# A change to a kernel

A Trainium2 kernel in raw Bass. Each change is traced through the code before it is run; then its result is given, and at the end why.

## The inputs

From the reference program:

~~~python
kernel_name = 'mk_conv_attn_hybrid_d4_conv_nhwc384_r4_16881e'
~~~

The reference program's inputs, by name, type and shape:

~~~text
x: float32 [16, 16, 16, 96]
L0_conv_ln1_w: float32 [96]
L0_conv_ln1_b: float32 [96]
L0_conv_qkv_w: float32 [96, 288]
L0_conv_qkv_b: float32 [288]
L0_conv_proj_w: float32 [96, 96]
L0_conv_proj_b: float32 [96]
L0_conv_rpb_table: float32 [225, 12]
L0_conv_ln2_w: float32 [96]
L0_conv_ln2_b: float32 [96]
L0_conv_mlp_w1: float32 [96, 384]
L0_conv_mlp_b1: float32 [384]
L0_conv_mlp_w2: float32 [384, 96]
L0_conv_mlp_b2: float32 [96]
L1_conv_n1_g: float32 [96]
L1_conv_n1_b: float32 [96]
L1_conv_w_in: float32 [96, 192]
L1_conv_b_in: float32 [192]
L1_conv_k_conv: float32 [3, 3, 1, 192]
L1_conv_on_g: float32 [192]
L1_conv_on_b: float32 [192]
L1_conv_w_out: float32 [192, 96]
L1_conv_b_out: float32 [96]
L1_conv_n2_g: float32 [96]
L1_conv_n2_b: float32 [96]
L1_conv_w1: float32 [96, 384]
L1_conv_b1: float32 [384]
L1_conv_w2: float32 [384, 96]
L1_conv_b2: float32 [96]
L2_attn_Wqkv: float32 [96, 1152]
L2_attn_Wproj: float32 [384, 96]
L2_attn_bproj: float32 [96]
L2_ffn_W1: float32 [384, 96]
L2_ffn_b1: float32 [384]
L2_ffn_W2: float32 [96, 384]
L2_ffn_b2: float32 [96]
L3_attn_Wk: float32 [96, 96]
L3_attn_Wq: float32 [96, 96]
L3_attn_Wv: float32 [96, 96]
L3_attn_Wp: float32 [96, 96]
L3_attn_bp: float32 [96]
L3_ffn_gate_w: float32 [96, 4]
L3_ffn_gate_b: float32 [4]
L3_ffn_w1: float32 [4, 96, 384]
L3_ffn_b1: float32 [4, 384]
L3_ffn_w2: float32 [4, 384, 96]
L3_ffn_b2: float32 [4, 96]
~~~

## The kernel

This version passes the check below. Parts that the changes do not touch are left out, as marked.

~~~python
from contextlib import ExitStack
import numpy as np
import concourse.bass as bass
from concourse import mybir
F32 = mybir.dt.float32
BF16 = mybir.dt.bfloat16
ALU = mybir.AluOpType
ACT = mybir.ActivationFunctionType
AX = mybir.AxisListType
P = 128
IMAGES = 16
SIDE = 16
TOK = SIDE * SIDE
# ... lines 14 to 30 left out
GT = 2 * GIMG
# ... lines 32 to 50 left out
    def sb(self, name, shape, dt=F32, ctx=None):
        return (ctx or self.ctx).enter_context(self.nc.sbuf_tensor(name, shape, dt))
# ... lines 53 to 71 left out
def keep_warm(pe, k, out, times=1):
    n = out.shape[-1] // P
    for _ in range(times):
        pe.matmul(out.rearrange("p (a c) -> p a c", c=P), k.identb[:], k.causal[:, None, :].broadcast_to([P, n, P]),
                  start=True, stop=True, skip_group_check=True)
# ... lines 77 to 80 left out
def normalise(pool, k, s, n, count, y, bias, free, tiles=None):
# ... lines 82 to 91 left out
    after(pool, s["T"], free)
# ... lines 93 to 114 left out
        last = dve.bn_stats(k.stats[:, t, :], k.X[:, bass.ds(n * count + t, 1), :])
    last.then_inc(s["bn"], 1)
    alone(dve, k)
    dve.wait_ge(s["bn"], n + 1)
    for t in range(count):
        last = dve.bn_aggr(k.aggr[:, t, :], k.stats[:, t, :])
    last.then_inc(s["ag"], 1)
    dve.wait_ge(s["ag"], n + 1)
    dve.tensor_copy(tiles_of(k.MV, n * count, count), k.aggr[:, 0:count, :]).then_inc(s["mv"], 1)
def add_and_stats(dve, k, s, n, count, new, replace=False):
    add_new(dve, k, s, n, count, new, replace)
# ... lines 126 to 132 stand in the diff
    s = k.sems("set", "x0 x1 x2 x3 w wr pad ones bv bvwp bp cst bias bn ag mv")
    sb = k.sb
    k.X = sb("X", [P, TILES, C])
    k.MV = sb("MV", [P, TILES, 2])
    k.ident = sb("ident", [P, P])
    k.identb = sb("identb", [P, P], BF16)
    k.causal = sb("causal", [P, P], BF16)
    k.eps = sb("eps", [P, 8, 1])
    k.minus_half = sb("minus_half", [P, 8, 1])
# ... lines 142 to 147 left out
    k.hT = [sb(f"hT{i}", [C, 512]) for i in range(2)]
    loads, table_loads = [], []
    def weight(name, shape, src, dst=None):
        t = sb(name, shape)
        loads.append((t[:] if dst is None else dst(t), src))
        return t
    def column(name, src):
        return weight(name, [src.shape[0], 1], src[:, None])
    def row(name, src):
        return weight(name, [P, src.shape[0]], src[None, :].broadcast_to([P, src.shape[0]]))
    k.g1, k.b1 = column("w_g1", a["L0_conv_ln1_w"]), column("w_b1", a["L0_conv_ln1_b"])
    k.wqkv0 = weight("w_qkv0", [P, 3 * C], a["L0_conv_qkv_w"], lambda t: t[0:C, :])
# ... lines 160 to 163 left out
    k.wp0 = weight("w_p0", [C, C], a["L0_conv_proj_w"])
    bp0 = row("w_bp0", a["L0_conv_proj_b"])
    k.bp0 = sb("bp0", [P, C])
    k.headmask = weight("headmask", [C, H0 // 3], a["headmask"])
# ... lines 168 to 176 left out
    def mlp(p, g, b, w1, b1, w2, b2):
        return dict(g=column(p + "g", g), b=column(p + "b", b), w1=weight(p + "w1", [C, HID], w1),
                    b1=weight(p + "b1", [P, KH], b1.rearrange("(k p) -> p k", p=P)),
                    w2=weight(p + "w2", [P, KH, C], w2.rearrange("(k p) c -> p k c", p=P)), b2=row(p + "b2", b2))
    stage = weight("causal_f", [P, P], a["causal"])
# ... lines 182 to 187 left out
    k.win = weight("w_in", [C, CI], a["L1_conv_w_in"])
    k.bin = weight("b_in", [C, 2], a["L1_conv_b_in"].rearrange("(j p) -> p j", p=C))
# ... lines 190 to 192 left out
    k.ong = weight("on_g", [C, 2], a["L1_conv_on_g"].rearrange("(j p) -> p j", p=C))
    k.onb = weight("on_b", [C, 2], a["L1_conv_on_b"].rearrange("(j p) -> p j", p=C))
    k.wout = weight("w_out", [C, 2, C], a["L1_conv_w_out"].rearrange("(j p) c -> p j c", p=C))
    k.bout = row("b_out", a["L1_conv_b_out"])
    k.perm = weight("perm", [P, P], a["perm"])
    k.mixer = weight("mixer", [P, 2, TOK], a["mixer"].rearrange("(j p) t -> p j t", p=P))
# ... lines 199 to 202 left out
    for part, t in enumerate((k.wq2, k.wk2)):
        for p in range(PAIRS2):
            base = part * H2 * D2 + p * 2 * D2
            loads.append((t[:, p, :, 0:D2], a["L2_attn_Wqkv"][:, base:base + 2 * D2].rearrange("c (h d) -> c h d", h=2)))
    k.wv2 = weight("w_v2", [C, H2 * D2], a["L2_attn_Wqkv"][:, 2 * H2 * D2:3 * H2 * D2])
# ... lines 208 to 212 left out
    k.ones2 = weight("ones2", [P, 1], a["ones2"])
    k.bp2 = row("w_bp2", a["L2_attn_bproj"])
    k.fb1 = weight("f_b1", [P, KH], a["L2_ffn_b1"].rearrange("(k p) -> p k", p=P))
    k.fb2 = row("f_b2", a["L2_ffn_b2"])
    k.wqv3, k.wk3 = sb("w_qv3", [C, H3, 2 * D3]), sb("w_k3", [C, H3, 2 * D3])
    loads.append((k.wqv3[:, :, 0:D3], a["L3_attn_Wq"].rearrange("c (g d) -> c g d", d=D3)))
    loads.append((k.wqv3[:, :, D3:2 * D3], a["L3_attn_Wv"].rearrange("c (g d) -> c g d", d=D3)))
    loads.append((k.wk3[:, :, 0:D3], a["L3_attn_Wk"].rearrange("c (g d) -> c g d", d=D3)))
    k.wp3 = sb("w_p3", [P, H3, C])
# ... lines 222 to 228 stand in the diff
    k.ew1 = weight("e_w1", [C, EXPERTS, HID], a["L3_ffn_w1"].rearrange("e c h -> c e h"))
    k.eb1 = weight("e_b1", [P, EXPERTS, KH], a["L3_ffn_b1"].rearrange("e (k p) -> p e k", p=P))
    k.ew2 = weight("e_w2", [P, EXPERTS, KH, C], a["L3_ffn_w2"].rearrange("e (k p) c -> p e k c", p=P))
    k.eb2 = weight("e_b2", [P, EXPERTS, C], a["L3_ffn_b2"][None, :, :].broadcast_to([P, EXPERTS, C]))
    k.lower = weight("lower", [P, EXPERTS, EXPERTS], a["lower"][None, :, :].broadcast_to([P, EXPERTS, EXPERTS]))
    k.g76, k.g19 = HID // GROUPS, C // GROUPS
    k.less1, k.less2 = sb("f_less1", [k.g76, GROUPS, C]), sb("f_less2", [k.g19, GROUPS, HID])
    k.part = sb("f_part", [P, 2, GROUPS])
    k.mean = sb("f_mean", [P, 2, GROUPS])
    k.f1 = weight("f_w1", [k.g76, GROUPS, C], a["L2_ffn_W1"][0:GROUPS * k.g76, :].rearrange("(g o) c -> o g c", g=GROUPS))
    k.f2 = weight("f_w2", [k.g19, GROUPS, HID], a["L2_ffn_W2"][0:GROUPS * k.g19, :].rearrange("(g o) c -> o g c", g=GROUPS))
# ... lines 240 to 250 left out
    def gpsimd(pool):
# ... lines 252 to 261 left out
        yield
        pool.wait_ge(s["wr"], 16 * len(table_loads))
        pool.tensor_copy(k.bias0[:].rearrange("p h k -> p k h"), bias0r[:, ::-1, :]).then_inc(s["bias"], 1)
        yield
# ... lines 266 to 278 left out
    def vector(dve):
        dve.memset(k.wqkv0[C:P, :], 0.0).then_inc(s["pad"], 1)
        yield
# ... lines 282 to 285 left out
        yield
# ... lines 287 to 290 left out
        last = dve.bn_stats(k.stats[:, t, :], k.X[:, 2 * i + t, None, :])
# ... lines 292 to 294 left out
        last = dve.bn_aggr(k.aggr[:, t, :], k.stats[:, t, :])
# ... lines 296 to 299 left out
def window_attention(k, bank, begin):
    nc = k.nc
    s = k.sems("wa", LN_SEMS + "late init pad bq T hT qk q kx vp v sc add mx sub exp pt pte av rec a oT oTe pj")
    with ExitStack() as ctx:
        def sb(name, shape, dt=F32):
            return k.sb("wa_" + name, shape, dt, ctx)
# ... lines 306 to 316 left out
        rec = sb("rec", [P, H0 // 2, 2, 1])
        A = [sb(f"a{i}", [P, 2, C]) for i in range(2)]
        AT = sb("at", [C, TOK])
        scale = float(D0) ** -0.5
        with nc.Block() as block:
# ... lines 322 to 328 left out
            def _(pool):
                run = begin.gpsimd(pool)
                next(run)
                def norm(n):
                    pool.wait_ge(k.sem["set"]["mv"], n + 1)
                    if n == 0:
                        pool.wait_ge(k.sem["set"]["bp"], 1)
                    normalise(pool, k, s, n, 2, k.Y[n % 2][:, 0:2, :], k.bp0, n - 1, 0 if n == 0 else None)
                norm(0)
                pool.tensor_scalar(bqs[:], k.bq0[:], scale, 0.0, ALU.mult, ALU.add).then_inc(s["bq"], 1)
                norm(1)
                next(run)
                norm(2)
                for u in range(HALVES):
# ... lines 343 to 345 left out
                    if u % 2 == 0 and u // 2 + 3 < IMAGES:
                        norm(u // 2 + 3)
# ... lines 348 to 350 left out
            def _(pe):
                def tokens_t(n):
# ... lines 353 to 357 left out
                    last.then_inc(s["T"], 1)
                def queries_keys(n):
                    pe.wait_ge(s["hT"], n + 1)
# ... lines 361 to 369 left out
                def scores(u):
# ... lines 371 to 381 left out
                    last.then_inc(s["sc"], 1)
                def probs_t(u, b):
                    pe.wait_ge(s["exp"], u + 1)
# ... lines 385 to 390 left out
                def attend(u):
# ... lines 392 to 401 left out
                    last.then_inc(s["av"], 1)
                def outputs_t(n):
                    pe.wait_ge(s["a"], 2 * n + 2)
                    pe.wait_ge(s["hT"], min(n + 5, IMAGES))
# ... lines 406 to 408 left out
                def project(n):
# ... lines 410 to 412 left out
                    last.then_inc(s["pj"], 1)
                begin.tensor(pe)
                keep_warm(pe, k, bank[3][:], 16)
                pe.wait_ge(s["pad"], 1)
                pe.wait_ge(k.sem["set"]["pad"], 1)
# ... lines 418 to 438 left out
            def _(act):
# ... lines 440 to 444 left out
                def exps(u):
                    act.wait_ge(s["sub"], u + 1)
                    act.activation(S[u % 4][:], S[u % 4][:], ACT.Exp).then_inc(s["exp"], 1)
# ... lines 448 to 451 left out
                def tokens(n):
                    act.wait_ge(s["T"], n + 1)
                    after(act, s["vp"], n - 1)
                    act.activation(h2[n % 2][0:C], bank[0][0:C, 0:TOK].rearrange("p (v k) -> p v k", v=4)[:, :, None, :].broadcast_to([C, 4, 2, WTOK]),
                                   ACT.Identity, bias=k.b1[:], scale=k.g1[:]).then_inc(s["hT"], 1)
# ... lines 457 to 470 left out
                act.wait_ge(s["pad"], 1)
# ... lines 472 to 488 left out
            def _(dve):
                def heads_out(u):
                    n, t = u // 2, u % 2
                    dve.wait_ge(s["av"], u + 1)
# ... lines 493 to 495 left out
                    dve.reciprocal(rec[:], o[:, :, 16:18, None]).then_inc(s["rec"], 1)
                    dve.wait_ge(s["rec"], u + 1)
                    dve.tensor_tensor(A[n % 2][:, t, :].rearrange("p (j i d) -> p j i d", j=H0 // 2, i=2),
                                      o[:, :, 0:16].rearrange("p j (i d) -> p j i d", i=2),
                                      rec[:].broadcast_to([P, H0 // 2, 2, D0]), ALU.mult).then_inc(s["a"], 1)
                def residual(n):
                    dve.wait_ge(s["pj"], n + 1)
# ... lines 503 to 510 left out
                def biased_scores(u):
                    x = S[u % 4]
                    dve.wait_ge(s["sc"], u + 1)
# ... lines 514 to 520 left out
                run = begin.vector(dve)
# ... lines 522 to 524 left out
                last.then_inc(s["init"], 1)
                dve.wait_ge(s["init"], 1)
# ... lines 527 to 531 left out
                last.then_inc(s["pad"], 1)
# ... lines 533 to 547 left out
def mlp(k, bank, prefix, w):
    nc = k.nc
    s = k.sems(prefix, LN_SEMS + "T hT up gelu down")
    steps = TILES // 4
    with ExitStack() as ctx:
        G = [k.sb(f"{prefix}_G{i}", [P, KH, 512], F32, ctx) for i in range(2)]
        with nc.Block() as block:
# ... lines 555 to 562 left out
            def _(pe):
# ... lines 564 to 571 left out
                def body(n, slot, first):
# ... lines 573 to 576 left out
                    last.then_inc(s["T"], 1)
                    if not first:
                        down(n - 1, 1 - slot)
                    pe.wait_ge(s["hT"], n + 1)
                    after(pe, s["gelu"], KH * (n - 1))
                    for j in range(KH):
                        pe.matmul(bank[3 * slot + j][:], w["w1"][:, j * P:(j + 1) * P], k.hT[slot][:], start=True, stop=True).then_inc(s["up"], 1)
# ... lines 584 to 594 left out
            def _(dve):
# ... lines 596 to 599 left out
                def body(n, slot, first):
                    dve.wait_ge(s["T"], n + 1)
                    after(dve, s["up"], KH * (n - 1))
                    dve.tensor_scalar(k.hT[slot][:], bank[6][0:C, :], w["g"][:], w["b"][:], ALU.mult, ALU.add).then_inc(s["hT"], 1)
# ... lines 604 to 609 left out
def conv_mixer(k, bank):
    nc = k.nc
    s = k.sems("cm", LN_SEMS + "z T hT in p taps acc1 conv ct loc mix bn2 ag2 va2 rs2 z2 zT zTe out diag init")
    with ExitStack() as ctx:
        def sb(name, shape, dt=F32):
            return k.sb("cm_" + name, shape, dt, ctx)
# ... lines 616 to 624 left out
        with nc.Block() as block:
            @block.gpsimd
            def _(pool):
# ... lines 628 to 631 left out
                last.then_inc(s["init"], 1)
                pool.wait_ge(s["init"], 1)
# ... lines 634 to 642 left out
                def norm(n, slot):
                    normalise(pool, k, s, n, 2, k.Y[slot][:, 0:2, :], k.bout, n - 1)
# ... lines 645 to 654 left out
            def _(pe):
# ... lines 656 to 680 left out
                def tokens(n, slot):
# ... lines 682 to 685 left out
                    last.then_inc(s["T"], 1)
                def widen(n, slot):
                    pe.wait_ge(s["hT"], n + 1)
# ... lines 689 to 702 left out
                def conv_t(n, slot):
# ... lines 704 to 709 left out
                    last.then_inc(s["ct"], 1)
# ... lines 711 to 729 left out
            def _(act):
                act.wait_ge(s["init"], 1)
                def zt(n):
# ... lines 733 to 738 left out
                def tokens(n, slot):
                    act.wait_ge(s["T"], n + 1)
# ... lines 741 to 744 left out
                    last.then_inc(s["hT"], 1)
# ... lines 746 to 756 left out
                def body(n, slot, first, last):
# ... lines 758 to 766 left out
                    act.wait_ge(s["ct"], n + 1)
# ... lines 768 to 818 left out
def centre_weights(pool, k, s):
# ... lines 820 to 823 left out
    for i, (n, w, cols) in enumerate(((k.g76, k.f1, C), (k.g19, k.f2, HID))):
        pool.tensor_scalar(k.mean[:, i, :], k.mean[:, i, :], 1.0 / (n * cols), 0.0, ALU.mult, ALU.add).then_inc(s["mean"], 1)
    pool.wait_ge(s["mean"], 2)
    for i, (n, w, cols) in enumerate(((k.g76, k.f1, C), (k.g19, k.f2, HID))):
        pool.tensor_tensor(w[:], w[:], k.mean[0:n, i, :, None].broadcast_to([n, GROUPS, cols]), ALU.subtract).then_inc(s["centre"], 1)
        pool.wait_ge(s["centre"], i + 1)
def full_attention(k, bank):
    nc = k.nc
    s = k.sems("fa", LN_SEMS + "sum total mean centre less sign init pad T hT pj e sc nm zt aug st exp av otr rec nrm ote out")
    with ExitStack() as ctx:
        def sb(name, shape, dt=F32):
            return k.sb("fa_" + name, shape, dt, ctx)
        A = [sb(f"a{i}", [P, PAIRS2, TOK]) for i in range(2)]
        B = [sb(f"b{i}", [P, PAIRS2, TOK]) for i in range(2)]
        V = [sb(f"v{i}", [P, 2, H2, 64]) for i in range(2)]
        Z = [sb(f"z{i}", [P, 2, P]) for i in range(2)]
        E = [sb(f"e{i}", [P, 2, 2, TOK]) for i in range(2)]
# ... lines 841 to 846 left out
        UNITS = IMAGES * PAIRS2
        blocks1 = T1[:].rearrange("p (b d) -> p b d", d=32)
        blocks2 = T2[:].rearrange("p (b d) -> p b d", d=32)
        with nc.Block() as block:
            @block.gpsimd
            def _(pool):
# ... lines 853 to 855 left out
                last.then_inc(s["init"], 1)
                pool.wait_ge(s["init"], 1)
                for t in V:
                    last = pool.memset(t[:].rearrange("p c h (i d) -> p (c h i) d", i=2)[:, :, HALF:HALF + 1], 1.0)
                last.then_inc(s["init"], 1)
# ... lines 861 to 866 left out
            def _(pe):
                def scores(v):
# ... lines 869 to 877 left out
                    last.then_inc(s["sc"], 1)
                def maxima_t(v):
                    pe.wait_ge(s["nm"], v + 1)
                    for c in range(2):
                        last = pe.transpose(bank[2 * (v % 2) + c][:, 0:P], Z[v % 2][:, c, :], k.ident[:])
                    last.then_inc(s["zt"], 1)
                def shifted(v):
                    n, p, b = v // PAIRS2, v % PAIRS2, 2 * (v % 2)
                    pe.wait_ge(s["aug"], v + 1)
                    for c in range(2):
                        for i in range(2):
                            rows = slice(64 * i, 64 * i + 64)
                            last = pe.matmul(bank[b + i][:, c * TOK:(c + 1) * TOK], B[n % 2][rows, p, c * P:(c + 1) * P],
                                             A[n % 2][rows, p, :], start=True, stop=True)
                    last.then_inc(s["st"], 1)
                def values(v):
                    n, p = v // PAIRS2, v % PAIRS2
                    pe.wait_ge(s["exp"], v + 1)
# ... lines 896 to 902 left out
                    last.then_inc(s["av"], 1)
                def out(n):
                    pe.wait_ge(s["ote"], PAIRS2 * (n + 1))
                    pe.wait_ge(s["hT"], min(n + 3, IMAGES))
# ... lines 907 to 911 left out
                def tokens(m):
# ... lines 913 to 916 left out
                    last.then_inc(s["T"], 1)
                def project(m, j, b):
                    if j == 0:
                        pe.wait_ge(s["hT"], m + 1)
# ... lines 921 to 926 left out
                    last.then_inc(s["pj"], 1)
# ... lines 928 to 966 left out
            def _(act):
                def exps(v):
                    b = 2 * (v % 2)
                    act.wait_ge(s["st"], v + 1)
                    after(act, s["av"], v - 1)
                    act.activation(E[v % 2][:], k.banks[:, b:b + 2, :].rearrange("p i (c q) -> p i c q", c=2), ACT.Exp).then_inc(s["exp"], 1)
                def tokens(m):
                    act.wait_ge(s["T"], m + 1)
                    after(act, s["pj"], 6 * (m - 1))
                    act.activation(k.hT[m % 2][:, 0:TOK], bank[6][0:C, 0:TOK], ACT.Copy).then_inc(s["hT"], 1)
                def project(m, j, b):
                    act.wait_ge(s["pj"], 6 * m + j + 1)
# ... lines 979 to 981 left out
                    if j < 2:
                        act.activation(A[m % 2][:, pair, :], bank[b][:].rearrange("p (a b) -> p a b", a=2), ACT.Copy, scale=scale).then_inc(s["e"], 1)
                    elif j < 4:
                        act.activation(B[m % 2][:, pair, :], bank[b][:].rearrange("p (a b) -> p a b", a=2), ACT.Identity, bias=k.ones2[:]).then_inc(s["e"], 1)
# ... lines 986 to 990 left out
                act.wait_ge(s["init"], 2)
# ... lines 992 to 1013 left out
            def _(dve):
                def maxima(v):
                    b = 2 * (v % 2)
                    dve.wait_ge(s["sc"], v + 1)
                    after(dve, s["zt"], v - 1)
                    dve.tensor_reduce(Z[v % 2][:].rearrange("p c (i d) -> p i c d", i=2)[:, :, :, D2],
                                      k.banks[:, b:b + 2, :].rearrange("p i (c q) -> p i c q", c=2), AX.X, ALU.max, negate=True).then_inc(s["nm"], 1)
                def shift(v):
                    n, p, b = v // PAIRS2, v % PAIRS2, 2 * (v % 2)
                    q = A[n % 2][:, p, :].rearrange("p (c t) -> p c t", c=2)
                    dve.wait_ge(s["zt"], v + 1)
                    dve.tensor_tensor(q, q, k.banks[:, b:b + 2, 0:P], ALU.add).then_inc(s["aug"], 1)
                def pair_out(v):
                    n, p = v // PAIRS2, v % PAIRS2
                    dve.wait_ge(s["av"], v + 1)
                    after(dve, s["nrm"], v)
                    dve.transpose(T1[:], bank[4 + v % 2][:, 0:TOK]).then_inc(s["otr"], 1)
                    dve.wait_ge(s["otr"], v + 1)
                    dve.reciprocal(rc[:], blocks1[:, :, HALF:HALF + 1]).then_inc(s["rec"], 1)
                    dve.wait_ge(s["rec"], v + 1)
                    after(dve, s["ote"], v)
                    dve.tensor_tensor(blocks2[:, :, 0:HALF], blocks1[:, :, 0:HALF],
                                      rc[:].broadcast_to([P, TOK // 32, HALF]), ALU.mult).then_inc(s["nrm"], 1)
                    dve.wait_ge(s["nrm"], v + 1)
                    if p == 0:
                        after(dve, s["out"], n - 1)
                    dve.transpose(OT[n % 2][:, p, :], T2[:]).then_inc(s["ote"], 1)
# ... lines 1041 to 1054 left out
                last.then_inc(s["pad"], 1)
                dve.wait_ge(s["pad"], 1)
# ... lines 1057 to 1074 left out
def binary_ffn(k, bank, ctx, nxt):
    s = k.sem["bf"]
    def sb(name, shape, dt=F32):
        return k.sb("bf_" + name, shape, dt, ctx)
    w1T = sb("w1T", [C, HID])
    w2T = sb("w2T", [P, KH, C])
    hT = sb("hT", [C, GT * P])
# ... lines 1082 to 1094 left out
    def gpsimd(pool):
        run = nxt.gpsimd(pool)
# ... lines 1097 to 1104 left out
    def tensor(pe):
        def up(g):
            pe.wait_ge(s["hT"], g + 1)
            for j in range(KH):
                for i in range(2):
                    u = 2 * j + i
                    after(pe, s["h"], 6 * g + u - 3)
                    pe.matmul(bank[2 + u % 4][:, 0:half], w1T[:, j * P:(j + 1) * P], hT[:, i * half:(i + 1) * half], start=True, stop=True).then_inc(s["up"], 1)
# ... lines 1113 to 1121 left out
        def tokens(g):
# ... lines 1123 to 1126 left out
            last.then_inc(s["T"], 1)
# ... lines 1128 to 1136 left out
        run = nxt.tensor(pe)
        for g in range(GROUPS + 1):
# ... lines 1139 to 1150 left out
            if g == GROUPS:
                next(run)
# ... lines 1153 to 1155 left out
            if g == GROUPS - 1:
                next(run)
        for _ in run:
            pass
    def scalar(act):
        def tokens(g):
            act.wait_ge(s["T"], g + 1)
            after(act, s["up"], 6 * g)
            for i in range(2):
                last = act.activation(hT[:, i * half:(i + 1) * half], bank[i][0:C, 0:half], ACT.Copy)
            last.then_inc(s["hT"], 1)
        tokens(0)
        run = nxt.scalar(act)
        for g in range(GROUPS):
# ... lines 1170 to 1177 left out
            else:
                next(run)
# ... lines 1180 to 1182 left out
        for _ in run:
            pass
    def vector(dve):
        run = nxt.vector(dve)
        next(run)
# ... lines 1188 to 1223 left out
        for g in range(GROUPS + 1):
# ... lines 1225 to 1230 left out
            else:
                next(run)
            if g >= 1:
                quantised_output(g - 1)
        for _ in run:
            pass
    return Stage(gpsimd, tensor, scalar, vector)
def causal_attention(k, bank, ctx, nxt):
    s = k.sem["ca"]
    prev = k.sem["bf"]
    NJ = 4
    NG = IMAGES // NJ
    UN = 2 * H3
    UNITS = NG * UN
    R = TOK * H3
    def sb(name, shape, dt=F32):
        return k.sb("ca_" + name, shape, dt, ctx)
    A = [sb(f"a{i}", [P, R]) for i in range(2)]
    B = [sb(f"b{i}", [P, R]) for i in range(2)]
    V = [sb(f"v{i}", [P, 2 * H3, NJ, 2 * D3]) for i in range(2)]
    Z = [sb(f"z{i}", [P, 2, P]) for i in range(2)]
    E = [sb(f"e{i}", [P, NJ, 3 * P]) for i in range(2)]
    T1 = sb("t1", [P, TOK])
    T2 = sb("t2", [P, TOK])
# ... lines 1255 to 1261 stand in the diff
        return slice(32 * j, 32 * j + n)
# ... lines 1263 to 1268 stand in the diff
        last.then_inc(s["init"], 1)
        pool.wait_ge(s["init"], 1)
# ... lines 1271 to 1282 stand in the diff
        def scores(u, p, c):
            n, h = u // UN, u % UN // 2
            for jj in range(2):
                j = 2 * p + jj
                pe.matmul(bank[j][:, c * P:(2 * c + 1) * P], A[n % 2][strip(j, D3), cols(h, c, c + 1)],
                          B[n % 2][strip(j, D3), cols(h, 0, c + 1)], start=(c == 0), stop=False, skip_group_check=True)
        def shifted(u, p, c):
# ... lines 1290 to 1297 stand in the diff
                                 mask[:, None, :].broadcast_to([P, 2, P]), start=False, stop=True, skip_group_check=True)
            return last
        def products(u):
            p = u % 2
            new, old = u < UNITS, 1 <= u <= UNITS
            if new:
                if u % UN == 0:
                    pe.wait_ge(s["abe"], 6 * (u // UN + 1))
                after(pe, s["exp"], u - 1)
                if u // UN == NG - 1 or u % UN in (4, 5, 6):
                    keep_warm(pe, k, bank[2 * p][:])
            if old:
                pe.wait_ge(s["aug"], u)
            for c in range(2):
# ... lines 1312 to 1324 stand in the diff
                last = pe.transpose(bank[2 * (u % 2) + c][:, 3 * P:4 * P], Z[u % 2][:, c, :], k.ident[:])
# ... lines 1326 to 1332 stand in the diff
            elif h == 1:
                after(pe, s["oc"], NJ * (n - 1) + 1)
            for c in range(2):
                for j in range(NJ):
                    last = pe.matmul(bank[4][strip(j), c * P:TOK], V[n % 2][:, 2 * h + c, j, :], E[step % 2][:, j, 2 * c * P:(c + 2) * P],
                                     start=(c == 0), stop=(c == 1), skip_group_check=True)
            last.then_inc(s["av"], 1)
        def tokens(m, i):
            if i == 0:
                pe.wait_ge(s["y"], m + 1)
                after(pe, s["abe"], 6 * m)
                after(pe, s["v"], 3 * m)
            elif m == 1:
# ... lines 1346 to 1348 left out
            last.then_inc(s["T"], 1)
        def project(m, q, b, i):
            if q == 0 and i == 0:
                pe.wait_ge(s["hT"], 2 * m + 2)
            g = 2 * (q % 3) + i
            w = k.wqv3 if q < 3 else k.wk3
            for j in range(NJ):
                last = pe.matmul(bank[b][strip(j), i * TOK:(i + 1) * TOK], w[:, g, :], k.hT[j // 2][:, j % 2 * TOK:(j % 2 + 1) * TOK],
                                 start=True, stop=True)
            if i == 1:
                last.then_inc(s["ab"], 1)
        def value_rows(m, q, b):
            for i in range(4):
                last = pe.transpose(bank[b][:, i * P:(i + 1) * P], A[m % 2][:, (4 * q + i) * P:(4 * q + i + 1) * P], k.ident[:])
            last.then_inc(s["vt"], 1)
        def out(n, i):
            if i == 0:
                if n == NG - 1:
                    pe.wait_ge(k.sem["ex"]["gate"], 1)
                pe.wait_ge(s["ote"], H3 * (n + 1))
                pe.wait_ge(s["otr"], min(H3 * (n + 1) + 1, UNITS // 2))
            for g in range(3 * i, 3 * i + 3):
                for j in range(NJ):
                    last = pe.matmul(bank[4 + j][0:C, 0:TOK], k.wp3[strip(j), g, :],
                                     OT[n % 2][strip(j)].rearrange("p (t g) -> p g t", g=H3)[:, g, :], start=(g == 0), stop=(g == H3 - 1))
            if i == 1:
                last.then_inc(s["pj"], 1)
        def out_t(n, half):
            pe.wait_ge(s["oc"], NJ * (n + 1))
# ... lines 1378 to 1380 left out
            last.then_inc(s["bt"], 1)
        def work(u, i):
            n, slot = u // UN, u % UN
            m, fetch, write = n + 1, n + 1 < NG, n >= 1
            if slot == 0 and fetch:
                tokens(m, i)
            elif slot == 1 and fetch:
# ... lines 1388 to 1390 left out
            elif slot == 2 and fetch:
                project(m, 1, 5, i)
            elif slot == 3 and fetch:
                project(m, 2, 6, i)
            elif slot == 4 and fetch:
                if i == 0:
                    pe.wait_ge(s["abe"], 6 * m + 1)
                project(m, 3, 7, i)
            elif slot == 5 and write:
                if fetch and i == 0:
                    pe.wait_ge(s["abe"], 6 * m + 4)
                out(n - 1, i)
            elif slot == 6 and fetch:
                if i == 0:
                    pe.wait_ge(s["abe"], 6 * m + 2)
                    after(pe, s["oc"], NJ * (n - 1) + 2)
                project(m, 4, 5, i)
            elif slot == 7 and write:
                out_t(n - 1, i)
            elif slot == 8 and fetch:
                if i == 0:
                    pe.wait_ge(s["abe"], 6 * m + 5)
                project(m, 5, 5, i)
            elif slot in (9, 10) and not fetch and i == 0 and u < UNITS:
                next(run)
            elif slot == 9 and fetch and i == 0:
                pe.wait_ge(s["abe"], 6 * m + 3)
                after(pe, s["x"], 2 * n - 1)
                value_rows(m, 0, 6)
            elif slot == 10 and fetch and i == 0:
                pe.wait_ge(s["abe"], 6 * m + 6)
                value_rows(m, 1, 5)
            elif slot == 11 and fetch and i == 0:
                pe.wait_ge(s["abe"], 6 * m + 4)
                after(pe, s["x"], 2 * n)
                value_rows(m, 2, 7)
        run = nxt.tensor(pe)
# ... lines 1428 to 1432 left out
        pe.wait_ge(s["abe"], 3)
        for q in range(3):
            value_rows(0, q, (2, 3, 4)[q])
        yield
        work(0, 0)
        products(0)
        yield
        work(0, 1)
        for u in range(1, UNITS + 1):
# ... lines 1442 to 1452 left out
        values(UNITS // 2 - 1)
        next(run)
# ... lines 1455 to 1461 left out
    def scalar(act):
        def exps(u):
            act.wait_ge(s["st"], u + 1)
            after(act, s["av"], u // 2 - 1)
            p = u % 2
            act.activation(E[u // 2 % 2][:, 2 * p:2 * p + 2, :], k.banks[:, 2 * p:2 * p + 2, 0:3 * P], ACT.Exp).then_inc(s["exp"], 1)
        def tokens(m, i):
            act.wait_ge(s["T"], 2 * m + i + 1)
            after(act, s["ab"], 6 * m)
            act.activation(k.hT[i][:], bank[(5 if m else 0) + i][0:C, :], ACT.Copy).then_inc(s["hT"], 1)
        def project(m, q, b):
            act.wait_ge(s["ab"], 6 * m + q + 1)
# ... lines 1474 to 1478 left out
            if q < 3:
                act.activation(dst, src, ACT.Copy, scale=k.rows3[:, 0:1]).then_inc(s["abe"], 1)
            else:
                act.activation(dst, src, ACT.Identity, bias=k.rows3[:, 1:2]).then_inc(s["abe"], 1)
        def value_rows(m, q, b):
            act.wait_ge(s["vt"], 3 * m + q + 1)
# ... lines 1485 to 1488 left out
        def out(n):
            act.wait_ge(s["pj"], n + 1)
            after(act, s["bt"], 2 * n)
            for j in range(NJ):
                act.activation(OC[:, j, :], bank[4 + j][0:C, 0:TOK], ACT.Copy).then_inc(s["oc"], 1)
# ... lines 1494 to 1507 left out
        run = nxt.scalar(act)
# ... lines 1509 to 1512 left out
        yield
        for q in range(3, 6):
            project(0, q, (5, 0, 1)[q - 3])
        act.wait_ge(s["init"], 2)
        for q in range(3):
            value_rows(0, q, (2, 3, 4)[q])
        for u in range(UNITS + 2):
# ... lines 1520 to 1522 left out
            if u in (UNITS - 3, UNITS - 1):
                next(run)
        next(run)
        out(NG - 1)
        for _ in run:
            pass
    def vector(dve):
        def maxima(u):
            p = u % 2
            dve.wait_ge(s["sc"], u + 1)
            after(dve, s["zt"], u - 1)
# ... lines 1534 to 1536 left out
            last.then_inc(s["nm"], 1)
        def shift(u):
            n, h, p = u // UN, u % UN // 2, u % 2
            half = slice(64 * p, 64 * p + 64)
            q = A[n % 2][half, h * TOK:(h + 1) * TOK].rearrange("p (c t) -> p c t", c=2)
            dve.wait_ge(s["zt"], u + 1)
            dve.scalar_tensor_tensor(out=q, in0=q, scalar=k.rows3[half, 2:3], in1=k.banks[half, 2 * p:2 * p + 2, 3 * P:4 * P],
                                     op0=ALU.mult, op1=ALU.add).then_inc(s["aug"], 1)
        def heads_out(step):
            n, h = step // H3, step % H3
            dve.wait_ge(s["av"], step + 1)
            after(dve, s["nrm"], step)
            dve.transpose(T1[:], bank[4][:, 0:TOK]).then_inc(s["otr"], 1)
            dve.wait_ge(s["otr"], step + 1)
            dve.reciprocal(rc[:], blocks1[:, :, 0:1]).then_inc(s["rec"], 1)
            dve.wait_ge(s["rec"], step + 1)
            after(dve, s["ote"], step)
            dve.tensor_tensor(blocks2[:, :, D3:2 * D3], blocks1[:, :, D3:2 * D3],
                              rc[:].broadcast_to([P, TOK // 32, D3]), ALU.mult).then_inc(s["nrm"], 1)
            dve.wait_ge(s["nrm"], step + 1)
            if h == 0:
                after(dve, s["pj"], n - 1)
            dve.transpose(OT[n % 2][:, h * TOK:(h + 1) * TOK], T2[:]).then_inc(s["ote"], 1)
        def residual(n, half):
            dve.wait_ge(s["bt"], 2 * n + half + 1)
# ... lines 1562 to 1565 left out
        last.then_inc(s["pad"], 1)
        dve.wait_ge(s["pad"], 1)
        yield
        run = nxt.vector(dve)
        for u in range(1, UNITS + 3):
            n, slot = u // UN, u % UN
            if u <= UNITS:
                maxima(u - 1)
            if u == 1:
                yield
            if slot in (8, 9) and n >= 1:
                statistics(dve, k, s, 2 * (n - 1) + slot - 8, 4)
            if u <= UNITS:
                shift(u - 1)
            if u in (UNITS - 2, UNITS):
                next(run)
# ... lines 1582 to 1586 left out
        for half in range(2):
            residual(NG - 1, half)
        for half in range(2):
            statistics(dve, k, s, 2 * (NG - 1) + half, 4)
        for _ in run:
            pass
    return Stage(gpsimd, tensor, scalar, vector)
def experts(k, bank, ctx, out):
# ... lines 1595 to 1601 left out
    def sb(name, shape, dt=F32):
        return k.sb("ex_" + name, shape, dt, ctx)
# ... lines 1604 to 1612 left out
    def gpsimd(pool):
# ... lines 1614 to 1624 left out
                pool.wait_ge(s["g4"], n + 1)
                after(pool, s["g3"], u)
                pool.tensor_tensor(tmp[0][:], tmp[0][:], tmp[1][:], ALU.add).then_inc(s["g5"], 1)
            x = k.X[:].rearrange("p (s t) c -> p s t c", t=4)[:, bass.ds(n, 1), :, :]
            alone(pool, k)
            pool.wait_ge(s["g5"], (EXPERTS - 1) * (n + 1))
            pool.tensor_tensor(x, x, tmp[0][:, None, :, :], ALU.add).then_inc(s["xb"], 1)
        def norm(n, slot):
            pool.wait_ge(prev["mv"], n + 1)
            if n < 2:
                pool.wait_ge(prev["T"], 6 + 2 * n)
            normalise(pool, k, s, n, 4, k.Y[slot][:, 0:4, :], None, n - 1, 4 * n)
        norm(0, 0)
        for n, slot, first, last in order:
            if not last:
                norm(n + 1, 1 - slot)
            bias(n, slot)
        yield
    def tensor(pe):
        def tokens(n, slot):
            pe.wait_ge(s["y"], n + 1)
            after(pe, s["hT"], n)
            if n < 2:
                pe.wait_ge(prev["x"], 6 + 2 * n)
            for t in range(4):
                last = pe.transpose(bank[6][0:C, t * P:(t + 1) * P], k.Y[slot][:, t, :], k.ident[:])
            last.then_inc(s["T"], 1)
        def gate(n, slot):
            pe.wait_ge(s["hT"], n + 1)
            after(pe, s["gate"], GATE * (n - 1) + 1)
            for t in range(4):
                last = pe.matmul(bank[7][:, t * EXPERTS:(t + 1) * EXPERTS], k.hT[slot][:, t * P:(t + 1) * P], k.gw[:], start=True, stop=True)
            last.then_inc(s["gl"], 1)
        def up(n, e, slot):
            for j in range(KH):
                v = KH * e + j
                after(pe, s["gelu"], UP * n + v + 1 - NB)
                pe.matmul(bank[v % NB][:], k.ew1[:, e, j * P:(j + 1) * P], k.hT[slot][:], start=True, stop=True).then_inc(s["up"], 1)
# ... lines 1663 to 1672 left out
        yield
        gate(0, 0)
        yield
        pe.wait_ge(prev["exp"], 2 * H3 * IMAGES // 4)
        up(0, 0, 0)
        yield
        up(0, 1, 0)
        yield
        for n, slot, first, last in order:
            for e in range(EXPERTS):
# ... lines 1683 to 1686 left out
                elif not first:
# ... lines 1688 to 1693 left out
    def scalar(act):
        def tokens(n, slot):
            act.wait_ge(s["T"], n + 1)
            after(act, s["up"], UP * (n - 1))
            after(act, s["gl"], n - 1)
            act.activation(k.hT[slot][:], bank[6][0:C, :], ACT.Copy).then_inc(s["hT"], 1)
        def exps(n, slot):
            act.wait_ge(s["gate"], GATE * n + 3)
            act.activation(L[slot][:], L[slot][:], ACT.Exp).then_inc(s["exp"], 1)
# ... lines 1703 to 1709 left out
        yield
        exps(0, 0)
        yield
        gelus(0, 0)
        yield
        for n, slot, first, last in order:
# ... lines 1716 to 1722 left out
    def vector(dve):
# ... lines 1724 to 1733 left out
        def top2(n, slot):
            w = L[slot]
            dve.wait_ge(s["exp"], n + 1)
# ... lines 1737 to 1743 left out
            dve.tensor_tensor(ge[:], other, own, ALU.is_ge).then_inc(s["gate"], 1)
# ... lines 1745 to 1775 left out
        yield
        top2(0, 0)
        yield
        for n, slot, first, last in order:
# ... lines 1780 to 1791 left out
    def sync(sp):
        dst = out.rearrange("b (y i) c d -> (i c) (b y) d", y=2)
        for n in range(steps):
            sp.wait_ge(s["acc"], 4 * EXPERTS * (n + 1))
            sp.dma_start(dst[:, 4 * n:4 * n + 4, :], k.X[:, 4 * n:4 * n + 4, :]).then_inc(s["st"], 16)
        sp.wait_ge(s["st"], 16 * steps)
    return Stage(gpsimd, tensor, scalar, vector, sync)
def build(nc, a, out):
    with ExitStack() as ctx:
        k = Core(nc, ctx)
        k.banks = ctx.enter_context(nc.psum_tensor("bank", [P, 8, 512], F32))
        bank = [k.banks[:, i, :] for i in range(8)]
# ... lines 1804 to 1806 left out
        for i, (phase, more, norm) in enumerate(phases):
# ... lines 1808 to 1810 left out
        with ExitStack() as own:
            for name, sems in (("bf", BF_SEMS), ("ca", CA_SEMS), ("ex", EX_SEMS)):
# ... lines 1813 to 1835 left out
def constants():
    f = np.float32
    decay, gain = 0.6, 0.4
    d = np.abs(np.arange(SIDE)[:, None] - np.arange(SIDE)[None, :])
    scan = gain * decay ** d * (1 + (d == 0))
    eye = np.eye(SIDE)
    mixer = np.eye(TOK) + 0.25 * (np.kron(eye, scan) + np.kron(scan, eye))
    tok = np.arange(TOK).reshape(2, WS, 2, WS).transpose(0, 2, 1, 3).reshape(-1)
    return {
        "ident": np.eye(P, dtype=f),
        "mixer": mixer.astype(f),
        "perm": (tok[0:P, None] == np.arange(P)[None, :]).astype(f),
# ... lines 1848 to 1854 stand in the diff
    }
def kernel(**inputs):
    import concourse.bacc as bacc
    from concourse.bass_utils import run_bass_kernel_spmd
    nc = bacc.Bacc("TRN2", target_bir_lowering=False, num_devices=1)
    arrays = {name: np.ascontiguousarray(value) for name, value in inputs.items()}
    arrays.update(constants())
    a = {name: nc.dram_tensor(f"in_{name}", v.shape, mybir.dt.from_np(v.dtype), kind="ExternalInput").ap()
         for name, v in arrays.items()}
    out = nc.dram_tensor("out_tokens", (IMAGES, SIDE, SIDE, C), F32, kind="ExternalOutput").ap()
# ... lines 1865 to 1867 left out
~~~

## The check

Each version is built for the chip and then run in the instruction-level simulator with its race detector on. The run must end, and the outputs must be finite and agree with the reference within bounds. A version can fail by a data race, a semaphore race, a deadlock, NaN or inf, wrong values, a read of memory that it has not written, or a refusal by the build. The simulator fills memory that was never written with NaN and refuses most reads of bytes that still belong to an earlier tile.

## Change 1, to the kernel above

~~~diff
--- before.py
+++ after.py
@@ -126,7 +126,7 @@
     statistics(dve, k, s, n, count)
 LN_SEMS = "var centred rstd y xb x bn ag mv "
 BF_SEMS = LN_SEMS + "tw twe T hT up h am bc1 ar1 c1 clip gelu down z am2 bc2 ar2 c2 zc top0 inv0 top1 inv1"
-CA_SEMS = LN_SEMS + "init cmask pad T hT ab abe vt v sc nm zt aug st exp av otr rec nrm ote pj oc bt"
+CA_SEMS = LN_SEMS + "init cmask pad T hT ab abe vt v sc nm zt aug st exp sel av otr rec nrm ote pj oc bt"
 EX_SEMS = LN_SEMS + "T hT gl gate exp up gelu down acc g3 g4 g5 st"
 def setup(k, bank, a):
     nc = k.nc
@@ -222,7 +222,6 @@
     for j in range(4):
         loads.append((k.wp3[32 * j + D3:32 * j + 2 * D3, :, :], a["L3_attn_Wp"].rearrange("(g d) c -> d g c", d=D3)))
     k.rows3 = weight("rows3", [P, 3], a["rows3"])
-    k.causalt = weight("causal_t", [P, P], a["causalt"])
     k.bp3 = row("w_bp3", a["L3_attn_bp"])
     k.gw = weight("w_gate", [C, EXPERTS], a["L3_ffn_gate_w"])
     k.gb = row("b_gate", a["L3_ffn_gate_b"])
@@ -1255,7 +1254,6 @@
     rc = sb("rc", [P, TOK // 32, 1])
     OT = [sb(f"ot{i}", [P, R]) for i in range(2)]
     OC = sb("oc", [C, NJ, TOK])
-    causalT = sb("ct", [P, P], BF16)
     blocks1 = T1[:].rearrange("p (b d) -> p b d", d=32)
     blocks2 = T2[:].rearrange("p (b d) -> p b d", d=32)
     def strip(j, n=2 * D3):
@@ -1263,6 +1261,13 @@
     def cols(h, lo, hi):
         return slice(h * TOK + lo * P, h * TOK + hi * P)
     def gpsimd(pool):
+        def chosen(u):
+            p = u % 2
+            pool.wait_ge(s["exp"], u + 1)
+            for a in range(2):
+                e = E[u // 2 % 2][:, 2 * p:2 * p + 2, 2 * a * P:(2 * a + 1) * P]
+                last = pool.affine_select(e, e, [[0, 2], [1, P]], ALU.is_ge, 0.0, base=0, channel_multiplier=-1)
+            last.then_inc(s["sel"], 1)
         run = nxt.gpsimd(pool)
         for t in V:
             last = pool.memset(t[:], 0.0)
@@ -1271,12 +1276,13 @@
         for t in V:
             last = pool.memset(t[:, :, :, 0:1], 1.0)
         last.then_inc(s["init"], 1)
-        pool.tensor_copy(causalT[:], k.causalt[:]).then_inc(s["cmask"], 1)
         yield
         pool.wait_ge(prev["T"], GROUPS)
         for m in range(NG):
             pool.wait_ge(prev["mv"], min(-(-8 * (m + 1) // GT), GROUPS))
             normalise(pool, k, s, m, 2 * NJ, k.Y[m % 2][:], k.bp3, 2 * (m - 1), 2 * NJ * m)
+            for u in range(UN * m, UN * (m + 1)):
+                chosen(u)
         for _ in run:
             pass
     def tensor(pe):
@@ -1290,8 +1296,9 @@
             n, h = u // UN, u % UN // 2
             for jj in range(2):
                 j = 2 * p + jj
-                pe.matmul(bank[j][:, 2 * c * P:(c + 2) * P], B[n % 2][strip(j), cols(h, c, c + 1)],
-                          A[n % 2][strip(j), cols(h, c, 2)], start=(c == 0), stop=False, skip_group_check=True)
+                last = pe.matmul(bank[j][:, 2 * c * P:(c + 2) * P], B[n % 2][strip(j), cols(h, c, c + 1)],
+                                 A[n % 2][strip(j), cols(h, c, 2)], start=(c == 0), stop=(c == 1), skip_group_check=True)
+            return last
         def masked(p, mask):
             for jj in range(2):
                 last = pe.matmul(bank[2 * p + jj][:].rearrange("p (a c) -> p a c", a=2)[:, :, 0:P], k.identb[:],
@@ -1312,13 +1319,11 @@
                 if new:
                     scores(u, p, c)
                 if old:
-                    shifted(u - 1, 1 - p, c)
+                    last = shifted(u - 1, 1 - p, c)
+            if old:
+                last.then_inc(s["st"], 1)
             if new:
                 masked(p, k.causal).then_inc(s["sc"], 1)
-            if old:
-                if u == 1:
-                    pe.wait_ge(s["cmask"], 1)
-                masked(1 - p, causalT).then_inc(s["st"], 1)
         def maxima_t(u):
             pe.wait_ge(s["nm"], u + 1)
             for c in range(2):
@@ -1326,7 +1331,7 @@
             last.then_inc(s["zt"], 1)
         def values(step):
             n, h = step // H3, step % H3
-            pe.wait_ge(s["exp"], 2 * step + 2)
+            pe.wait_ge(s["sel"], 2 * step + 2)
             after(pe, s["otr"], step)
             if h == 0:
                 pe.wait_ge(s["v"], 3 * (n + 1))
@@ -1848,7 +1853,6 @@
         "headmask": (np.arange(C)[:, None] // D0 % (H0 // 3) == np.arange(H0 // 3)[None, :]).astype(f),
         "causal": np.where(np.arange(P)[:, None] >= np.arange(P)[None, :], 0.0, -1e30).astype(f),
         "ones2": (np.arange(P)[:, None] % 64 == D2).astype(f),
-        "causalt": np.where(np.arange(P)[:, None] <= np.arange(P)[None, :], 0.0, -1e30).astype(f),
         "rows3": np.tile(np.stack([np.where(np.arange(2 * D3) < D3, float(C) ** -0.5, 1.0), np.arange(2 * D3) == D3,
                                    np.arange(2 * D3) < D3], 1), (4, 1)).astype(f),
         "lower": (np.arange(EXPERTS)[None, :] < np.arange(EXPERTS)[:, None]).astype(f),
~~~

### Trace

1. The diff, hunk by hunk.
- `CA_SEMS` gains `sel`; `cmask` stays in the list.
- `setup` drops the weight `k.causalt` ([P, P] F32).
- `causal_attention` drops the SBUF tensor `causalT` ([P, P] BF16).
- `gpsimd` gains `chosen(u)`: a wait on `exp`, two `affine_select` on slices of `E`, an increment of `sel`.
- `gpsimd` drops the copy into `causalT` with its `cmask` increment, and calls `chosen(u)` for twelve units after each `normalise`.
- `shifted` gets `stop=(c == 1)` and returns its last matmul.
- `products` moves the `st` increment onto that matmul, and drops the `cmask` wait and the second `masked` call (banks 2(1-p), 2(1-p)+1).
- `values` waits on `sel` instead of `exp`.
- `constants` drops `causalt`.

2. Removed names. Does anything still read `k.causalt`, `causalT` or `a["causalt"]`? The only printed uses are the copy (removed), the `masked(1 - p, causalT)` call (removed) and the weight load (removed together with the constant). The only printed `cmask` increment and wait go together, so no wait is left without its increment. SBUF shrinks. The load count follows the list (`16 * len(table_loads)` is one such wait), so it follows the removal as far as the printed lines show.

3. Mask geometry. `shifted` writes `bank[j][:, 2 * c * P:(c + 2) * P]`: c=0 gives columns 0:256 (keys of block 0, queries of both blocks), c=1 gives 256:384 (keys of block 1, queries of block 1). The diagonal blocks are 0:128 and 256:384. `chosen` takes `2 * a * P:(2 * a + 1) * P`: a=0 gives 0:128, a=1 gives 256:384. They agree. The pattern `[[0, 2], [1, P]]` with `channel_multiplier=-1` gives column minus partition, kept where it is at least 0. The removed constant kept row <= column, the same set. The operand is [P, 2, P], and `E` is F32 in SBUF, so the Trainium skill's ban on GpSimd touching PSUM is not met.

4. Is the exp of an unmasked future score a danger? The maximum is still taken from scores masked by `masked(p, k.causal)`, so a future score may exceed it, and exp may be above 1. It becomes infinite only for a gap near 88; the scale `float(C) ** -0.5` in `rows3` makes that unlikely, though input values are not printed. The select then replaces the entry by 0.0 rather than multiplying it.

5. PSUM flags. For u=1, p=1: `scores(1, 1, c)` writes banks 2 and 3, and `shifted(0, 0, c)` writes banks 0 and 1. In bank 0, c=0 starts (clears the bits of the bank), and c=1 without start writes 256:384, where the bits are clear, so it overwrites. With the mask matmul gone nothing more needs to accumulate. In `scores` columns 128:256 likewise end without a stop, under the same `skip_group_check`, so `stop` on the second matmul only is no new state.

6. The `st` count. In `products(u)` with u=1..48 (UNITS = 4 * 12), `last` after the loop is the c=1, jj=1 matmul of `shifted`; one increment per u, so `exps(u)` waiting `st >= u + 1` is met by `products(u + 1)`. Matmuls complete in program order by the Trainium skill's TensorE page, so the earlier three matmuls are covered.

7. `E` reuse. `exps(u)` writes `E[u // 2 % 2]` after `av`; the `av` increment for a step follows `pe.wait_ge(s["sel"], 2 * step + 2)`, so the in-place select on that buffer is complete before the matmuls that lead to `av`. The write by `exps(u)` precedes `chosen(u)` through `exp >= u + 1`. Two selects per unit touch disjoint columns. If one `sel` increment covers both, do earlier cores lag? The Trainium skill says each Q7 core owns its 16 partitions, works through its own share in turn, and completion needs all eight. Closed.

8. Where the new waits stand in the Pool queue. The loop is now:
`for m in range(NG):` wait `prev["mv"]`, `normalise(... m ...)`, then `for u in range(UN * m, UN * (m + 1)): chosen(u)`.
NJ = 4, IMAGES = 16, so NG = 4; UN = 2 * H3, and slots reach 11 in `work`, so UN = 12. The order is normalise(0), chosen(0) to chosen(11), normalise(1), chosen(12) onwards.
Who needs normalise(1), and when? PE `tokens(m, i)` opens with `pe.wait_ge(s["y"], m + 1)` at i=0.

9. PE order by hand. After the three `value_rows(0, q, ...)`, the printed lines are `yield`, `work(0, 0)`, `products(0)`, `yield`, `work(0, 1)`, then `for u in range(1, UNITS + 1)`. In `work(0, 0)`: n=0, slot=0, m=1, `fetch` is 1 < 4, true. The branch `slot == 0 and fetch` calls `tokens(1, 0)`, which waits `y >= 2`.
The body of `normalise` that raises `y` is left out. Could one call raise it by two? The waits `y >= m + 1` here and `y >= n + 1` in `experts` count one per call; two per call would let tokens(1) start before its group was normalised. So `y` is 1 after normalise(0), and 2 only after normalise(1).

10. Can Pool reach normalise(1)? Before it stands chosen(0): `pool.wait_ge(s["exp"], 1)`. `exp` rises in ACT's `exps(0)`, which waits `st >= 1`. `st` rises first in `products(1)`, since `products(0)` has `old` false. `products(1)` is in the loop after `work(0, 0)` on the same in-order PE stream, so it is behind the wait `y >= 2`. The cycle: PE waits `y` = 2 from Pool; Pool waits `exp` = 1 from ACT; ACT waits `st` = 1 from PE.
Does any other stage break it? `nxt.gpsimd(pool)` is advanced in the printed code after the loop, and the expert stage's `norm` uses its own semaphores, so no other printed line raises this `y`. Before the change normalise(1) followed normalise(0) with no unit of attention between, with `free` at 2 * (1 - 1) = 0, so it could run early.

11. A later trip has the same shape: at group 1, `tokens(2, 0)` at u=12 waits `y >= 3`, while Pool sits in chosen(11) needing `exp >= 12`, hence products(12). Whether work(12, 0) precedes products(12) is in left-out lines; the first cycle does not depend on it.

12. Weighing. Mask, PSUM flags, `st` count and `E` ordering close. The Pool order against `work(0, 0)` is a cycle of three waits that no schedule avoids, met before any masked value is used. An infinite exp is only possible, and would come later. The forecast is a hang at the start of the causal attention.

Verdict before the run: it deadlocks (chance of passing: 3 in 100).

### Result

The version deadlocked.

~~~text
DeadlockException: Deadlock detected!
simulate(): machine quiescent with 26 timeline(s) still parked — deadlock:
  core 0 I-11747: parked on SemWait { wait: SyncWait { sync_type: semaphore, id: 178, ant_name: Some("ca_T"), wait_mode: sem_ge_imm, wait_value: Some(3), wait_reg: None }, receive_overhead_ns: 4 }
  core 0 I-12520: parked on SemWait { wait: SyncWait { sync_type: semaphore, id: 184, ant_name: Some("ca_sc"), wait_mode: sem_ge_imm, wait_value: Some(1), wait_reg: None }, receive_overhead_ns: 7 }
  core 0 I-13708: parked on SemWait { wait: SyncWait { sync_type: semaphore, id: 216, ant_name: Some("ex_acc"), wait_mode: sem_ge_imm, wait_value: Some(16), wait_reg: None }, receive_overhead_ns: 0 }
  core 0 I-8721: parked on SemWait { wait: SyncWait { sync_type: semaphore, id: 189, ant_name: Some("ca_exp"), wait_mode: sem_ge_imm, wait_value: Some(1), wait_reg: None }, receive_overhead_ns: 35 }
[cut]
~~~

## Trying a fix

Steps 9 and 10 found it: `ca_exp` 1 is Pool's `chosen(0)`, `ca_T` 3 ACT's `tokens(1, 0)`, `ca_sc` 1 DVE's `maxima(0)`; PE's line is cut. Every `normalise`, and the experts' `norm(0, 0)` too, needs a place before the selects that wait behind it.

~~~diff
--- before.py
+++ after.py
@@ -1282,6 +1282,8 @@
             pool.wait_ge(prev["mv"], min(-(-8 * (m + 1) // GT), GROUPS))
             normalise(pool, k, s, m, 2 * NJ, k.Y[m % 2][:], k.bp3, 2 * (m - 1), 2 * NJ * m)
-            for u in range(UN * m, UN * (m + 1)):
-                chosen(u)
+        for u in range(UNITS):
+            if u == UNITS - UN:
+                next(run)
+            chosen(u)
         for _ in run:
             pass
@@ -1641,4 +1643,5 @@
             normalise(pool, k, s, n, 4, k.Y[slot][:, 0:4, :], None, n - 1, 4 * n)
         norm(0, 0)
+        yield
         for n, slot, first, last in order:
             if not last:
~~~

`normalise(3)` needs `T` 4, reached in `work(0, 1)` before any `sel` wait. PE advances the experts at units 45 and 46, likely waiting on their `y`; `norm(0, 0)` now precedes `chosen(36)`. Its `mv` 1 comes at unit 20 and `T` 6 at unit 12, both within reach of the earlier selects. The risks are waits in left-out lines, such as `alone`, and a mask or race fault that the hang hid. Chance of passing: 84 in 100.

The patched version passed the check.

The pass confirms that the hang is gone and that mask, counts and `E` order hold in the check; the patched version was not run on a chip. It cures the fault and keeps the select. It orders more than the cycle asks: `chosen(0)` now stands behind `normalise(3)`, though the printed waits need less. The experts' `yield` rests partly on left-out lines and was not tested alone. No other printed place needs mending.

## Why change 1 failed

The deciding rule is that each engine runs its stream in order, so a semaphore wait holds back everything behind it on that engine, including work that the awaited increment itself depends on, directly or through other engines. That the waits close a cycle follows from the printed code and the parked waits. Before the change Pool ran its `normalise` calls with no wait on `exp` between them; the printed `after(pool, s["T"], free)` held the later calls only for tokens of earlier groups. A chip would hang on the same cycle (not run).

The trace in hindsight. Step 10 decided it, with step 9 supplying the wait on `y`; that step inferred one `y` per call from the consumers, since the body of `normalise` is left out, and the parked waits fit it. Step 11 leaves open what the order on Pool settles. Pool would sit in `chosen(11)` if `work(12, 0)` came before `products(12)`. The value 3 of `y` needs `normalise(2)`, behind `chosen(23)`, so that trip closes whichever of `work(12, 0)` and `products(12)` comes first. It was not run.

Step 10 noted that the experts' Pool stream is advanced only after the loop, but did not follow it. PE's `next(run)` at units 45 and 46 likely needs the experts' first norm, while Pool would still be waiting for `exp` up to 48. The patched version moves that norm before `chosen(36)`.

To carry over. When a wait is added to an engine's in-order stream, follow the awaited increment back through the other engines and list the work of this engine that it depends on, prefetches and the next stage's first work included. That work must stand before the new wait; work that the increment does not depend on may stay behind it.
